# A change to a kernel

A Trainium2 kernel in Tile. Each change is traced through the code before it is run; then its result is given, and at the end why.

## The inputs

The reference program's inputs, by name, type and shape:

~~~text
x: float32 [3125, 256]
src: int32 [53125]
dst: int32 [53125]
edge_type_16: int32 [53125]
edge_weight: float32 [53125]
L0_gnn_thetas: float32 [3, 256, 256]
L0_gnn_phis: float32 [3, 256, 256]
L0_gnn_gammas: float32 [3, 256]
L0_gnn_betas: float32 [3, 256]
L1_gnn_basis1: float32 [8, 256, 256]
L1_gnn_att1: float32 [16, 8]
L1_gnn_root1: float32 [256, 256]
L1_gnn_bias1: float32 [256]
L1_gnn_ln1_g: float32 [256]
L1_gnn_ln1_b: float32 [256]
L1_gnn_basis2: float32 [8, 256, 256]
L1_gnn_att2: float32 [16, 8]
L1_gnn_root2: float32 [256, 256]
L1_gnn_bias2: float32 [256]
L1_gnn_ln2_g: float32 [256]
L1_gnn_ln2_b: float32 [256]
L2_gnn_W: float32 [256, 256]
L2_gnn_b: float32 [256]
L3_gnn_Wqkv: float32 [256, 768]
L3_gnn_bqkv: float32 [768]
L3_gnn_ln_attn_g: float32 [256]
L3_gnn_ln_attn_b: float32 [256]
L3_gnn_ln_res_g: float32 [256]
L3_gnn_ln_res_b: float32 [256]
L3_gnn_W_in: float32 [256, 1024]
L3_gnn_b_in: float32 [1024]
L3_gnn_W_out: float32 [1024, 256]
L3_gnn_b_out: float32 [256]
~~~

## The kernel

This version passes the check below. Parts that the changes do not touch are left out, as marked.

~~~python
from contextlib import ExitStack
import numpy as np
import concourse.bass as bass
import concourse.tile as tile
from concourse import mybir
from concourse._compat import with_exitstack
F32 = mybir.dt.float32
BF = mybir.dt.bfloat16
I32 = mybir.dt.int32
AF = mybir.ActivationFunctionType
OP = mybir.AluOpType
AX = mybir.AxisListType
PSUM = bass.MemoryType.PSUM
DRAM = bass.MemoryType.DRAM
N = 3125
E = 53125
D = 256
T = 25
KS = [42, 24, 22, 21, 20, 20, 19, 18, 18, 17, 17, 17, 16, 16, 15, 15, 14, 14, 14, 13, 13, 12, 11, 10, 9]
NRS = [128] * 24 + [53]
SO = [sum(KS[:j]) for j in range(T)]
# ... lines 22 to 25 left out
KP = [k + 1 for k in KS]
# ... lines 27 to 41 left out
    if (KP[_j], NRS[_j]) not in MOFF:
# ... lines 43 to 48 left out
        kp, o, w = KP[j], MOFF[(KP[j], NRS[j])], WID[j]
# ... lines 50 to 58 left out
def bc(t, free, off=0, parts=None):
    a = t if isinstance(t, bass.AP) else t[:]
    p = list(a.ap[0])
    if parts is not None:
        p = [p[0], parts]
    return bass.AP(tensor=a.tensor, offset=a.offset + off, ap=[p] + [list(f) for f in free])
class Kern:
    def __init__(self, tc, ins, out, stop=None):
        self.tc, self.nc, self.i, self.out, self.stop = tc, tc.nc, ins, out, stop
        self.done = False
    def gather(self, out, table, idx, axis=0):
        self.nc.gpsimd.indirect_dma_start(
            out=out, out_offset=None, in_=table,
            in_offset=bass.IndirectOffsetOnAxis(ap=idx, axis=axis))
# ... lines 73 to 80 left out
        self.pos = self.cst.tile([128, S], I32, name="pos_nm")
        self.mask = self.cst.tile([128, S], F32, name="mask_nm")
# ... lines 83 to 90 left out
        self.x1t = self.dr.tile([T * 128, 256], F32, name="x1t")
        self.h1t = self.dr.tile([T * 128, 256], F32, name="h1t")
        self.yt = self.dr.tile([T * 128, 256], F32, name="yt")
        self.qvt = self.dr.tile([T * 128, 512], F32, name="qvt")
        self.kt = self.dr.tile([T * 128, 256], F32, name="kt")
        self.fl = [self.dr.tile([3, 128 * KP[j]], F32, name=f"fl{j}") for j in range(T)]
        self.xpc = ExitStack()
        xpp = self.xpc.enter_context(tc.tile_pool(name="xpp", bufs=1, side="right"))
        self.xp = [xpp.tile([128, D], F32, name=f"xp{j}") for j in range(T)]
# ... lines 100 to 124 left out
        with tc.tile_pool(name="fin", bufs=1) as fp, tc.tile_pool(name="finp", bufs=1, space=PSUM) as fpp:
# ... lines 126 to 134 left out
    def dump(self, tiles, key):
        if self.stop != key:
            return False
        for j in range(T):
            nr = NRS[j]
            self.scatter(tiles[j][:nr], j)
        self.done = True
        return True
    def scatter(self, src, j):
        nr = NRS[j]
        self.nc.gpsimd.indirect_dma_start(
            out=self.out, out_offset=bass.IndirectOffsetOnAxis(ap=self.nperm[:nr, j:j + 1], axis=0),
            in_=src, in_offset=None)
# ... lines 148 to 151 left out
        self.ident = cst.tile([128, 128], F32, name="ident")
# ... lines 153 to 161 left out
        self.ones = cst.tile([128, 128], F32, name="ones")
# ... lines 163 to 168 left out
        self.iop = cst.tile([128, 1], F32, name="iop")
        nc.gpsimd.iota(self.iop, pattern=[[0, 1]], base=0, channel_multiplier=1,
                       allow_small_or_imprecise_dtypes=True)
# ... lines 172 to 179 left out
        wp = ctx.enter_context(tc.tile_pool(name="w0", bufs=1))
        self.w0 = [wp.tile([128, 2, 512], F32, name=f"w0_{l}") for l in range(3)]
# ... lines 182 to 186 left out
        with tc.tile_pool(name="w0l", bufs=2) as lp, tc.tile_pool(name="w0p", bufs=2, space=PSUM) as pp:
# ... lines 188 to 199 left out
    def pre(self, ctx):
        nc, tc = self.nc, self.tc
        p = ctx.enter_context(tc.tile_pool(name="pre", bufs=1))
        pp = ctx.enter_context(tc.tile_pool(name="prep", bufs=2, space=PSUM))
# ... lines 204 to 233 left out
        zt = p.tile([1, PADF * 3], F32, name="zt")
# ... lines 235 to 241 left out
            tp = p2.tile([128, 2, 128], F32, name="tp")
# ... lines 243 to 255 left out
            pq = p2.tile([128, 256], F32, name="pq")
# ... lines 257 to 268 left out
        ep = pp.tile([128, T], F32, name="ep", tag="sm")
        nc.tensor.matmul(ep, self.uincl, cnt, start=True, stop=False)
        nc.tensor.matmul(ep, self.ones, cum, start=False, stop=True)
# ... lines 272 to 286 left out
        nc.vector.tensor_tensor(oh, bc(pay, [[5, T], [0, 64]], off=2), bc(self.iocb, [[0, T], [1, 64]]), OP.is_equal)
# ... lines 288 to 297 left out
        bp = pp.tile([128, 64], F32, name="bp", tag="sm")
        nc.tensor.matmul(bp, self.ustr, rr, start=True, stop=False)
        nc.tensor.matmul(bp, tb, self.ltstr, start=False, stop=True)
# ... lines 301 to 334 left out
        nc.vector.tensor_copy(self.key, ip_s[:, 2])
        t0 = self.tabs[0]
# ... lines 337 to 352 stand in the diff
            nc.vector.scalar_tensor_tensor(kc, self.key, 3.0, self.kcb, OP.mult, OP.add)
            nc.vector.tensor_scalar(f[:, T:2 * T], kc, float(3 * PADF), None, OP.is_gt)
            with tc.tile_pool(name="chk", bufs=1) as cp:
# ... lines 356 to 386 left out
                ps = tp_.tile([128, 2, 128], F32, name="tp")
# ... lines 388 to 391 left out
        def fetch(j):
            K, nr = KS[j], NRS[j]
            blk = bp.tile([128, KS[0] + 1, 3], F32, name="blk")
            tot = (2 * PADF + E) * 3
            w = (K + 1) * 3
            view = self.etab[0:tot // w * w].rearrange("(a b) -> a b", b=w)
            self.gather(blk[:nr, :K + 1].rearrange("p a b -> p (a b)"), view, self.idxb[:nr, j:j + 1], axis=1)
            m = self.mask[:nr, SO[j]:SO[j] + K]
            nc.vector.tensor_scalar(m, self.ioc[:nr, :K], self.key[:nr, j:j + 1], float(K + 1), OP.add, OP.is_ge)
            d = bp.tile([128, KS[0]], F32, name="dsel")
# ... lines 402 to 430 stand in the diff
                et = ep.tile([16, 1024], F32, name="et16")
# ... lines 432 to 446 stand in the diff
            if l == 0:
                fetch(0)
# ... lines 449 to 472 stand in the diff
                        nc.vector.tensor_tensor(acc[:nr, :g], prev[:nr, :g, :256], t[:nr, :g, :256], OP.max)
                        if g < 4:
# ... lines 475 to 503 stand in the diff
            sc = st.tile([128, 2, 2], F32, name=f"sc{l}")
            ve = st.tile([128, 2], F32, name=f"ve{l}")
# ... lines 506 to 509 left out
            nc.vector.tensor_tensor(ve, mv[:, :, 0], sc[:, 0], OP.mult)
            nc.vector.tensor_tensor(sc[:, 1], self.bet[:, l], ve, OP.subtract)
            for c0 in range(0, N, 512):
# ... lines 513 to 550 stand in the diff
        mv = pool.tile([128, 2], F32, name="ln_mv", bufs=4)
        rs = pool.tile([128, 1], F32, name="ln_rs", bufs=4)
        nc.vector.bn_stats(st[:nr], u)
# ... lines 554 to 559 stand in the diff
        nc = self.nc
# ... lines 561 to 567 stand in the diff
        return t
    def L1(self, ctx):
        nc, tc = self.nc, self.tc
        wp = ctx.enter_context(tc.tile_pool(name="l1w", bufs=1))
        em = wp.tile([128, MTOT], F32, name="emask")
        nc.scalar.dma_start(em, self.i["emask"])
        basis, root, bias, lg, lb = [], [], [], [], []
        for li in (1, 2):
# ... lines 576 to 588 left out
        w2 = wp.tile([128, 2, 256], F32, name="w2")
        nc.scalar.dma_start(w2, self.i["L2_gnn_W"].rearrange("(k p) o -> p k o", p=128))
        rc = wp.tile([128, T], F32, name="rc")
        nc.vector.tensor_scalar(rc, self.key, 1.0, None, OP.add)
        self.dinv = self.cst.tile([128, T], F32, name="dinv")
# ... lines 594 to 604 stand in the diff
                K, kp, nr, nch, wd = KS[j], KP[j], NRS[j], NCH[j], WID[j]
                mv = wk.tile([128, mvw], F32, name="mv")
                o = MOFF[(kp, nr)]
                nc.vector.tensor_tensor(
                    mv[:, :nch * wd * 8].rearrange("p (c w b) -> p c w b", c=nch, w=wd),
                    bc(em, [[wd, nch], [1, wd], [0, 8]], off=o),
                    bc(self.coef, [[16, nch], [0, wd], [1, 8]], off=CO[j] * 16 + li * 8), OP.mult)
                halves = [(0, min(nr, 64))] + ([(64, nr)] if nr > 64 else [])
                zt = [zp_.tile([128, 2, 512], F32, name="z") for _ in halves]
# ... lines 614 to 623 stand in the diff
                    n0, n1 = WIN[j][c]
                    for q, (a, b) in enumerate(halves):
# ... lines 626 to 628 left out
                        for h in range(2):
                            off = (c * wd + s0 - n0) * 8
                            nc.tensor.matmul(zt[q][:, h, (s0 - a) * 8:(s1 - a) * 8], g[:, h * 128:(h + 1) * 128],
                                             mv[:, off:off + (s1 - s0) * 8],
# ... lines 633 to 673 stand in the diff
        wq = wp.tile([128, 2, 768], F32, name="wq")
        nc.scalar.dma_start(wq, self.i["L3_gnn_Wqkv"].rearrange("(k p) o -> p k o", p=128))
        bq = wp.tile([1, 768], F32, name="bq")
        nc.scalar.dma_start(bq, self.i["L3_gnn_bqkv"].rearrange("(a b) -> a b", a=1))
        b2 = self.bcl(wp, "b2", self.i["L2_gnn_b"])
        ag = self.bcl(wp, "ag", self.i["L3_gnn_ln_attn_g"])
        ab = self.bcl(wp, "ab", self.i["L3_gnn_ln_attn_b"])
# ... lines 681 to 686 left out
        bi = wp.tile([128, 8], F32, name="bi")
        with nc.allow_non_contiguous_dma(reason="small"):
# ... lines 689 to 701 stand in the diff
                    g = gp.tile([128, 4, 256], F32, name="g2")
                    for k in range(min(4, K - k0)):
# ... lines 704 to 798 stand in the diff
        NT = 25
        big = ctx.enter_context(tc.tile_pool(name="sb", bufs=1))
# ... lines 801 to 808 left out
        xs = big.tile([P, NT, 256], F32, name="s_x")
        nc.sync.dma_start(xs, self.i["x"].rearrange("(t p) d -> p t d", p=P))
        dr = ctx.enter_context(tc.tile_pool(name="sdr", bufs=1, space=DRAM))
        tab = dr.tile([N, 256], F32, name="s_tab")
        htab = dr.tile([N, 4096], F32, name="s_h")
        qvt = dr.tile([N, 768], F32, name="s_qkv")
        scd = dr.tile([E, 8], F32, name="s_sc")
        mtd = dr.tile([N, 8], F32, name="s_m")
        ps2 = ctx.enter_context(tc.tile_pool(name="sps", bufs=2, space=PSUM))
        sm = ctx.enter_context(tc.tile_pool(name="ssm", bufs=2))
        dinv = big.tile([P, NT], F32, name="s_dinv")
# ... lines 820 to 825 left out
        def segsum(acc, width, build):
            with tc.tile_pool(name="sgg", bufs=2) as g, tc.tile_pool(name="sg1", bufs=1) as g1:
# ... lines 828 to 843 left out
        with tc.tile_pool(name="sl0", bufs=1) as b0:
            with ExitStack() as c1:
# ... lines 846 to 852 left out
                for l in range(3):
# ... lines 854 to 886 left out
                    for k in range(2):
                        nc.scalar.activation(hT[:, k], aT[:, k], AF.Relu, bias=sc[:, 1, k:k + 1], scale=sc[:, 0, k:k + 1])
            for t in range(NT):
                tp = ps2.tile([128, 2, 128], F32, name="s_tp")
# ... lines 891 to 897 stand in the diff
        with tc.tile_pool(name="sl1", bufs=1) as b1:
            nc.vector.tensor_copy(hs, xs)
            for li in (1, 2):
                with tc.tile_pool(name="sl1w", bufs=1) as bw, tc.tile_pool(name="sl1k", bufs=1) as bk:
# ... lines 902 to 926 left out
                with tc.tile_pool(name="sl1p", bufs=1) as bw, tc.tile_pool(name="sl1q", bufs=2) as bk:
# ... lines 928 to 936 left out
                    for t in range(NT):
# ... lines 938 to 944 left out
                        nc.vector.tensor_tensor(o15, o15, acc[:, t, :256], OP.add)
                        nc.vector.tensor_scalar(o15, o15, cnt[:, t:t + 1], None, OP.mult)
# ... lines 947 to 959 stand in the diff
            w2 = bw.tile([128, 2, 256], F32, name="s_w2")
            nc.sync.dma_start(w2, self.i["L2_gnn_W"].rearrange("(k p) o -> p k o", p=128))
# ... lines 962 to 971 left out
            for t in range(NT):
                u = bk.tile([P, 256], F32, name="s_u")
# ... lines 974 to 980 stand in the diff
            bq = self.bcl(bw, "s_bq", self.i["L3_gnn_bqkv"])
            ag = self.bcl(bw, "s_ag", self.i["L3_gnn_ln_attn_g"])
# ... lines 983 to 989 stand in the diff
                trn(h, ht)
                qk = bk.tile([P, 768], F32, name="s_qk")
# ... lines 992 to 1010 left out
            with tc.tile_pool(name="s_m1", bufs=1) as mp:
# ... lines 1012 to 1044 left out
        with tc.tile_pool(name="sl4", bufs=1) as bw, tc.tile_pool(name="sl4k", bufs=2) as bk:
# ... lines 1046 to 1055 left out
            for t in range(NT):
                rs = bk.tile([P, 8], F32, name="s_rs")
                nc.vector.tensor_scalar(rs, acc[:, t, 256:], 1e-30, None, OP.max)
                nc.vector.reciprocal(rs, rs)
                xx = bk.tile([P, 256], F32, name="s_xx")
                nc.vector.tensor_tensor(xx.rearrange("p (h d) -> p h d", d=32), acc[:, t, :256].rearrange("p (h d) -> p h d", d=32),
# ... lines 1062 to 1068 stand in the diff
                nc.vector.tensor_tensor(xx, xx, bo[:P], OP.add)
                yt = bk.tile([128, 2, P], F32, name="s_yt")
                trn(y, yt)
                gt = bk.tile([128, 8, P], F32, name="s_gt")
                for f in range(8):
                    ps = ps2.tile([128, 512], F32, name="s_ps")
                    for k in range(2):
                        nc.tensor.matmul(ps[:, :P], win[:, k, f * 128:(f + 1) * 128], yt[:, k], start=(k == 0), stop=(k == 1))
                    nc.scalar.activation(gt[:, f], ps[:, :P], AF.Gelu, bias=bi[:, f:f + 1])
                ps = ps2.tile([128, 512], F32, name="s_ps")
# ... lines 1079 to 1085 stand in the diff
_INS = ['x', 'src', 'dst', 'edge_type_16', 'edge_weight', 'L0_gnn_thetas', 'L0_gnn_phis', 'L0_gnn_gammas',
        'L0_gnn_betas', 'L1_gnn_basis1', 'L1_gnn_att1', 'L1_gnn_root1', 'L1_gnn_bias1', 'L1_gnn_ln1_g', 'L1_gnn_ln1_b',
# ... lines 1088 to 1104 left out
~~~

## The check

Each version is built for the chip and then run in the instruction-level simulator with its race detector on. The run must end, and the outputs must be finite and agree with the reference within bounds. A version can fail by a data race, a semaphore race, a deadlock, NaN or inf, wrong values, a read of memory that it has not written, or a refusal by the build. The simulator fills memory that was never written with NaN and refuses most reads of bytes that still belong to an earlier tile. Tile gives a tile its slot at its first write; tiles of one tag take their slots in the order in which the code first writes them, while other ready work may be reordered; a deadlock over slots is found when the kernel is built.

## Change 1, to the kernel above

~~~diff
--- before.py
+++ after.py
@@ -337,16 +337,36 @@
         nc.sync.dma_start(t0[:1536].rearrange("(c p) d -> p c d", p=128), pt[:, :12])
         nc.scalar.dma_start(t0[1536:3072].rearrange("(c p) d -> p c d", p=128), pt[:, 12:24])
         nc.scalar.dma_start(t0[3072:3125], pt[:53, 24])
+    def spawn(self, gen):
+        self.pend.append(gen)
+    def tick(self, n=1):
+        for _ in range(n):
+            for g in list(self.pend):
+                try:
+                    next(g)
+                except StopIteration:
+                    self.pend.remove(g)
+    def drain(self):
+        while self.pend:
+            self.tick()
     def L0(self, ctx):
         nc, tc = self.nc, self.tc
         bp = ctx.enter_context(tc.tile_pool(name="l0b", bufs=3))
-        gp = ctx.enter_context(tc.tile_pool(name="l0g", bufs=12))
+        gp = ctx.enter_context(tc.tile_pool(name="l0g", bufs=9))
         wk = ctx.enter_context(tc.tile_pool(name="l0w", bufs=2))
         st = ctx.enter_context(tc.tile_pool(name="l0s", bufs=1))
         pq_ = ctx.enter_context(tc.tile_pool(name="l0pq", bufs=2, space=PSUM))
         tp_ = ctx.enter_context(tc.tile_pool(name="l0tp", bufs=2, space=PSUM))
         pp_ = ctx.enter_context(tc.tile_pool(name="l0pp", bufs=3, space=PSUM))
-        blks, sels = {}, {}
+        ep = ctx.enter_context(tc.tile_pool(name="emp", bufs=2))
+        eps_ = ctx.enter_context(tc.tile_pool(name="emps", bufs=1, space=PSUM))
+        self.pend = []
+        blks, sels, fls = {}, {}, {}
+        att = st.tile([16, 16], F32, name="att")
+        nc.scalar.dma_start(att[:, :8], self.i["L1_gnn_att1"])
+        nc.scalar.dma_start(att[:, 8:], self.i["L1_gnn_att2"])
+        is15 = st.tile([16, 1], F32, name="is15")
+        nc.vector.tensor_scalar(is15, self.iop[:16], 15.0, None, OP.is_equal)
         def checks():
             f = self.flg
             kc = st.tile([128, T], F32, name="kc")
@@ -402,29 +422,38 @@
             sel = bp.tile([128, KS[0]], I32, name="sel")
             nc.vector.scalar_tensor_tensor(d[:nr, :K], blk[:nr, :K, 0], self.nf[:nr, j:j + 1], m, OP.subtract, OP.mult)
             nc.vector.tensor_scalar(sel[:nr, :K], d[:nr, :K], self.nf[:nr, j:j + 1], None, OP.add)
+            blks[j], sels[j] = blk, sel
+        def fetch2(j):
+            K, nr, blk = KS[j], NRS[j], blks[j]
             nc.vector.tensor_tensor(self.flg[:nr, j:j + 1], blk[:nr, K:K + 1, 0], self.nf[:nr, j:j + 1], OP.not_equal)
-            blks[j], sels[j] = blk, sel
+            fl = bp.tile([128, 3, KP[0]], F32, name="fl")
+            if nr < 128:
+                nc.vector.memset(fl, 0.0)
+            nc.vector.tensor_scalar(fl[:nr, 0, K:K + 1], self.iop[:nr], float(128 * j), None, OP.add)
+            nc.vector.tensor_copy(fl[:nr, 1, :K + 1], blk[:nr, :K + 1, 1])
+            nc.vector.tensor_tensor(fl[:nr, 2, :K], blk[:nr, :K, 2], self.mask[:nr, SO[j]:SO[j] + K], OP.mult)
+            nc.vector.tensor_copy(fl[:nr, 2, K:K + 1], blk[:nr, K:K + 1, 2])
+            fls[j] = fl
         def fetch_x(j):
             nr = NRS[j]
             self.gather(self.xp[j][:nr], self.i["x"], self.nperm[:nr, j:j + 1])
+            yield
+            yield
             tp = tp_.tile([128, 2, 128], F32, name="tp")
             for k in range(2):
                 nc.tensor.transpose(tp[:, k, :nr], self.xp[j][:nr, k * 128:(k + 1) * 128], self.ident[:nr, :nr])
+            yield
             nc.scalar.copy(self.xT[:, :, j * 128:j * 128 + nr], tp[:, :, :nr])
-        ep = ctx.enter_context(tc.tile_pool(name="emp", bufs=2))
-        eps_ = ctx.enter_context(tc.tile_pool(name="emps", bufs=1, space=PSUM))
-        att = st.tile([16, 16], F32, name="att")
-        nc.scalar.dma_start(att[:, :8], self.i["L1_gnn_att1"])
-        nc.scalar.dma_start(att[:, 8:], self.i["L1_gnn_att2"])
-        is15 = st.tile([16, 1], F32, name="is15")
-        nc.vector.tensor_scalar(is15, self.iop[:16], 15.0, None, OP.is_equal)
         def emprep(j):
             kp, nch, nr = KP[j], NCH[j], NRS[j]
             fl = self.fl[j]
             ema = ep.tile([KP[0], 128], F32, name="ema")
             nc.sync.dma_start(ema[:nch], fl[0:1, :nch * 128].rearrange("o (c e) -> (o c) e", e=128))
+            yield
+            yield
             ps = eps_.tile([128, 512], F32, name="emps")
             nc.tensor.transpose(ps[:, :nch], ema[:nch], self.ident[:nch, :nch])
+            yield
             nc.vector.tensor_copy(self.emi[:, CO[j]:CO[j] + nch], ps[:, :nch])
             for c0 in range(0, nch, 8):
                 g = min(8, nch - c0)
@@ -432,15 +461,47 @@
                 ew = ep.tile([16, 1024], F32, name="ew16")
                 nc.sync.dma_start(et[:, :g * 128], fl[1, c0 * 128:(c0 + g) * 128].partition_broadcast(16))
                 nc.sync.dma_start(ew[:, :g * 128], fl[2, c0 * 128:(c0 + g) * 128].partition_broadcast(16))
+                yield
                 nc.vector.scalar_tensor_tensor(et[:, :g * 128], et[:, :g * 128], self.iop[:16], ew[:, :g * 128], OP.is_equal, OP.mult)
                 q0 = (-(c0 * 128) + kp - 1) % kp
                 m = (g * 128 - q0 + kp - 1) // kp
                 v = bc(et, [[kp, m]], off=q0)
                 nc.vector.tensor_scalar(v, v, is15, None, OP.add)
+                yield
                 ps = eps_.tile([128, 512], F32, name="emps")
                 for c in range(g):
                     nc.tensor.matmul(ps[:, c * 16:c * 16 + 16], et[:, c * 128:c * 128 + 128], att, start=True, stop=True)
                 nc.scalar.copy(self.coef[:, CO[j] + c0:CO[j] + c0 + g].rearrange("p c b -> p (c b)"), ps[:, :g * 16])
+        def epil(l, j, acc, stat):
+            K, nr = KS[j], NRS[j]
+            pq = pq_.tile([128, 512], F32, name="pq")
+            for k in range(2):
+                nc.tensor.matmul(pq[:nr], self.xT[:, k, j * 128:j * 128 + nr], self.w0[l][:, k, :], start=(k == 0), stop=(k == 1))
+            nc.vector.tensor_tensor(acc[:nr, 0:2], acc[:nr, 0:2], acc[:nr, 2:4], OP.max)
+            nc.vector.tensor_tensor(acc[:nr, 0], acc[:nr, 0], acc[:nr, 1], OP.max)
+            yield
+            nc.vector.tensor_tensor(acc[:nr, 0], acc[:nr, 0], pq[:nr, :256], OP.max)
+            nc.vector.tensor_tensor(acc[:nr, 1], acc[:nr, 0], pq[:nr, 256:], OP.add)
+            yield
+            tp = tp_.tile([128, 2, 128], F32, name="tp")
+            for k in range(2):
+                nc.tensor.transpose(tp[:, k, :nr], acc[:nr, 1, k * 128:(k + 1) * 128], self.ident[:nr, :nr])
+            nc.scalar.activation(self.xT[:, :, j * 128:j * 128 + nr], tp[:, :, :nr], AF.Relu)
+            yield
+            for k in range(2):
+                nc.vector.bn_stats(stat[:, k, j], self.xT[:, k, j * 128:j * 128 + nr])
+        def x1gen(j):
+            nr = NRS[j]
+            tp = tp_.tile([128, 2, 128], F32, name="tp")
+            for k in range(2):
+                nc.tensor.transpose(tp[:nr, k, :], self.xT[:, k, j * 128:j * 128 + nr], self.ident)
+            yield
+            u = wk.tile([128, 256], F32, name="ptl", bufs=4)
+            nc.vector.tensor_tensor(u[:nr], tp[:nr].rearrange("p a b -> p (a b)"), self.xp[j][:nr], OP.add)
+            yield from self.ln(wk, u[:nr], self.xp[j][:nr], nr)
+            nc.sync.dma_start(self.x1t[j * 128:j * 128 + nr], self.xp[j][:nr])
+            yield
+            yield from self.tr(tp_, self.xp[j], self.xT[:, :, j * 128:j * 128 + nr], nr)
         for l in range(3):
             stat = st.tile([128, 2, T, 6], F32, name=f"stat{l}")
             rl = 257 if l == 0 else 256
@@ -449,24 +510,23 @@
                 fetch(1)
             for j in range(T):
                 K, nr = KS[j], NRS[j]
-                acc = wk.tile([128, 4, 256], F32, name="acc")
-                chunks = [(k, min(4, K - k)) for k in range(0, K, 4)]
+                if l == 0:
+                    if j + 2 < T:
+                        fetch(j + 2)
+                    self.spawn(fetch_x(j))
+                    fetch2(j)
+                if l == 1:
+                    self.spawn(emprep(j))
+                acc = wk.tile([128, 4, 256], F32, name="acc", bufs=3)
                 prev = None
-                if l == 0:
-                    fl = bp.tile([128, 3, KP[0]], F32, name="fl")
-                    if nr < 128:
-                        nc.vector.memset(fl, 0.0)
-                    nc.vector.tensor_scalar(fl[:nr, 0, K:K + 1], self.iop[:nr], float(128 * j), None, OP.add)
-                    nc.vector.tensor_copy(fl[:nr, 1, :K + 1], blks[j][:nr, :K + 1, 1])
-                    nc.vector.tensor_tensor(fl[:nr, 2, :K], blks[j][:nr, :K, 2], self.mask[:nr, SO[j]:SO[j] + K], OP.mult)
-                    nc.vector.tensor_copy(fl[:nr, 2, K:K + 1], blks[j][:nr, K:K + 1, 2])
-                for ci, (k0, g) in enumerate(chunks):
+                for ci, k0 in enumerate(range(0, K, 4)):
+                    g = min(4, K - k0)
                     t = gp.tile([128, 4, 257], F32, name="g")
                     for k in range(g):
                         idx = sels[j][:nr, k0 + k:k0 + k + 1] if l == 0 else self.pos[:nr, SO[j] + k0 + k:SO[j] + k0 + k + 1]
                         self.gather(t[:nr, k, :rl], self.tabs[l][:N], idx)
                     if l == 0:
-                        nc.scalar.copy(fl[:nr, 0, k0:k0 + g], t[:nr, :g, 256])
+                        nc.scalar.copy(fls[j][:nr, 0, k0:k0 + g], t[:nr, :g, 256])
                     if ci == 0:
                         prev = t
                     elif ci == 1:
@@ -475,29 +535,14 @@
                             nc.vector.tensor_copy(acc[:nr, g:], prev[:nr, g:, :256])
                     else:
                         nc.vector.tensor_tensor(acc[:nr, :g], acc[:nr, :g], t[:nr, :g, :256], OP.max)
+                    self.tick()
                 if l == 0:
-                    nc.vector.tensor_copy(self.pos[:nr, SO[j]:SO[j] + K], fl[:nr, 0, :K])
-                    nc.sync.dma_start(self.fl[j].rearrange("d (p k) -> p d k", p=128), fl[:, :, :K + 1])
-                    fetch_x(j)
-                    if j + 2 < T:
-                        fetch(j + 2)
-                pq = pq_.tile([128, 512], F32, name="pq")
-                for k in range(2):
-                    nc.tensor.matmul(pq[:nr], self.xT[:, k, j * 128:j * 128 + nr], self.w0[l][:, k, :], start=(k == 0), stop=(k == 1))
-                nc.vector.tensor_tensor(acc[:nr, 0:2], acc[:nr, 0:2], acc[:nr, 2:4], OP.max)
-                nc.vector.tensor_tensor(acc[:nr, 0], acc[:nr, 0], acc[:nr, 1], OP.max)
-                nc.vector.tensor_tensor(acc[:nr, 0], acc[:nr, 0], pq[:nr, :256], OP.max)
-                nc.vector.tensor_tensor(acc[:nr, 1], acc[:nr, 0], pq[:nr, 256:], OP.add)
-                tp = tp_.tile([128, 2, 128], F32, name="tp")
-                for k in range(2):
-                    nc.tensor.transpose(tp[:, k, :nr], acc[:nr, 1, k * 128:(k + 1) * 128], self.ident[:nr, :nr])
-                nc.scalar.activation(self.xT[:, :, j * 128:j * 128 + nr], tp[:, :, :nr], AF.Relu)
-                for k in range(2):
-                    nc.vector.bn_stats(stat[:, k, j], self.xT[:, k, j * 128:j * 128 + nr])
-                if l == 1:
-                    emprep(j)
-                if l == 0 and j == 3:
-                    checks()
+                    nc.vector.tensor_copy(self.pos[:nr, SO[j]:SO[j] + K], fls[j][:nr, 0, :K])
+                    nc.sync.dma_start(self.fl[j].rearrange("d (p k) -> p d k", p=128), fls[j][:, :, :K + 1])
+                    if j == 3:
+                        checks()
+                self.spawn(epil(l, j, acc, stat))
+            self.drain()
             mv = st.tile([128, 2, 2], F32, name=f"mv{l}")
             for k in range(2):
                 nc.vector.bn_aggr(mv[:, k], stat[:, k].rearrange("p a b -> p (a b)"))
@@ -513,38 +558,20 @@
                 c1 = min(c0 + 512, N)
                 for k in range(2):
                     nc.scalar.activation(self.xT[:, k, c0:c1], self.xT[:, k, c0:c1], AF.Relu, bias=sc[:, 1, k:k + 1], scale=sc[:, 0, k:k + 1])
-                if l < 2:
-                    for j in range(c0 // 128, (c1 + 127) // 128):
-                        nr = NRS[j]
+                for j in range(c0 // 128, (c1 + 127) // 128):
+                    nr = NRS[j]
+                    if l < 2:
                         pq = pp_.tile([128, 256], F32, name="pp")
                         for k in range(2):
                             nc.tensor.matmul(pq[:nr], self.xT[:, k, j * 128:j * 128 + nr], self.w0[l + 1][:, k, :256], start=(k == 0), stop=(k == 1))
                         ptl = wk.tile([128, 256], F32, name="ptl", bufs=4)
                         nc.vector.tensor_copy(ptl[:nr], pq[:nr])
                         nc.sync.dma_start(self.tabs[l + 1][j * 128:j * 128 + nr], ptl[:nr])
-            if l == 2 and self.stop != "h02":
-                for j in range(T):
-                    nr = NRS[j]
-                    tp = tp_.tile([128, 2, 128], F32, name="tp")
-                    for k in range(2):
-                        nc.tensor.transpose(tp[:nr, k, :], self.xT[:, k, j * 128:j * 128 + nr], self.ident)
-                    u = wk.tile([128, 256], F32, name="ptl", bufs=4)
-                    nc.vector.tensor_tensor(u[:nr], tp[:nr].rearrange("p a b -> p (a b)"), self.xp[j][:nr], OP.add)
-                    self.ln(wk, u[:nr], self.xp[j][:nr], nr)
-                    nc.sync.dma_start(self.x1t[j * 128:j * 128 + nr], self.xp[j][:nr])
-                    self.tr(tp_, self.xp[j], self.xT[:, :, j * 128:j * 128 + nr], nr)
-                self.dump(self.xp, "x1")
-            if self.stop == f"h0{l}":
-                for j in range(T):
-                    nr = NRS[j]
-                    tp = tp_.tile([128, 2, 128], F32, name="tp")
-                    for k in range(2):
-                        nc.tensor.transpose(tp[:nr, k, :], self.xT[:, k, j * 128:j * 128 + nr], self.ident)
-                    o = wk.tile([128, 256], F32, name="ptl", bufs=4)
-                    nc.vector.tensor_copy(o[:nr], tp[:nr].rearrange("p a b -> p (a b)"))
-                    self.scatter(o[:nr], j)
-                self.done = True
-                return
+                    else:
+                        self.spawn(x1gen(j))
+                        self.tick()
+            self.drain()
+        self.dump(self.xp, "x1")
     def ln(self, pool, u, out, nr):
         nc = self.nc
         st = pool.tile([128, 6], F32, name="ln_st", bufs=4)
@@ -554,6 +581,7 @@
         nc.vector.bn_aggr(mv[:nr], st[:nr])
         nc.vector.tensor_scalar(rs[:nr], mv[:nr, 1:2], EPS, None, OP.add)
         nc.scalar.activation(rs[:nr], rs[:nr], AF.Sqrt)
+        yield
         nc.vector.reciprocal(rs[:nr], rs[:nr])
         nc.vector.tensor_scalar(out, u, mv[:nr, 0:1], rs[:nr], OP.subtract, OP.mult)
     def tr(self, psp, src, dst, nr, name="tp"):
@@ -561,7 +589,11 @@
         tp = psp.tile([128, 2, 128], F32, name=name)
         for k in range(2):
             nc.tensor.transpose(tp[:, k, :nr], src[:nr, k * 128:(k + 1) * 128], self.ident[:nr, :nr])
+        yield
         nc.scalar.copy(dst, tp[:, :, :nr])
+    def lnf(self, *a):
+        for _ in self.ln(*a):
+            pass
     def bcl(self, pool, name, ap):
         t = pool.tile([128, ap.shape[0]], F32, name=name)
         self.nc.scalar.dma_start(t, ap.partition_broadcast(128))
@@ -594,11 +626,53 @@
         nc.scalar.activation(self.dinv, rc, AF.Sqrt)
         nc.vector.reciprocal(self.dinv, self.dinv)
         nc.vector.reciprocal(rc, rc)
-        gp = ctx.enter_context(tc.tile_pool(name="l1g", bufs=20))
+        gp = ctx.enter_context(tc.tile_pool(name="l1g", bufs=24))
         wk = ctx.enter_context(tc.tile_pool(name="l1k", bufs=2))
         zp_ = ctx.enter_context(tc.tile_pool(name="l1z", bufs=2, space=PSUM))
         yp_ = ctx.enter_context(tc.tile_pool(name="l1y", bufs=1, space=PSUM))
         mvw = max(NCH[j] * WID[j] * 8 for j in range(T))
+        def epil(li, j, zt, zs, halves):
+            nr = NRS[j]
+            q = len(halves) - 1
+            self.evac(zs, zt, halves, q)
+            y2 = yp_.tile([128, 256], F32, name="y2")
+            for h in range(2):
+                nc.tensor.matmul(y2[:nr], self.xT[:, h, j * 128:j * 128 + nr], root[li][:, h], start=(h == 0), stop=False)
+            nc.tensor.matmul(y2[:nr], self.ones[0:1, :nr], bias[li], start=False, stop=True)
+            yield
+            yp = yp_.tile([128, 256], F32, name="yp")
+            for b in range(8):
+                for h in range(2):
+                    nc.tensor.matmul(yp[:nr], zs[:, h, b, :nr], basis[li][:, b, h, :], start=(b + h == 0), stop=(b + h == 8))
+                if b == 3:
+                    yield
+            yield
+            t = wk.tile([128, 256], F32, name="t")
+            nc.scalar.activation(t[:nr], yp[:nr], AF.Copy, scale=rc[:nr, j:j + 1])
+            u = wk.tile([128, 256], F32, name="u")
+            nc.vector.tensor_tensor(u[:nr], t[:nr], y2[:nr], OP.add)
+            yield from self.ln(wk, u[:nr], t[:nr], nr)
+            nc.vector.tensor_tensor(t[:nr], t[:nr], lg[li][:nr], OP.mult)
+            nc.vector.tensor_tensor(t[:nr], t[:nr], lb[li][:nr], OP.add)
+            if li == 0:
+                hh = wk.tile([128, 256], F32, name="hh")
+                nc.scalar.activation(hh[:nr], t[:nr], AF.Relu)
+                nc.sync.dma_start(self.h1t[j * 128:j * 128 + nr], hh[:nr])
+                yield
+                yield from self.tr(yp_, hh, self.xT[:, :, j * 128:j * 128 + nr], nr)
+            else:
+                nc.vector.scalar_tensor_tensor(u[:nr], t[:nr], 0.0, self.xp[j][:nr], OP.max, OP.add)
+                yield from self.ln(wk, u[:nr], self.xp[j][:nr], nr)
+                yield
+                xt = wk.tile([128, 2, 128], F32, name="xt")
+                yield from self.tr(yp_, self.xp[j], xt[:, :, :nr], nr)
+                yw = yp_.tile([128, 256], F32, name="yw")
+                for h in range(2):
+                    nc.tensor.matmul(yw[:nr], xt[:, h, :nr], w2[:, h], start=(h == 0), stop=(h == 1))
+                yield
+                hh = wk.tile([128, 256], F32, name="hh")
+                nc.scalar.activation(hh[:nr], yw[:nr], AF.Copy, scale=self.dinv[:nr, j:j + 1])
+                nc.sync.dma_start(self.yt[j * 128:j * 128 + nr], hh[:nr])
         for li in range(2):
             table = (self.x1t, self.h1t)[li]
             for j in range(T):
@@ -614,10 +688,6 @@
                 first = [True, True]
                 zs = wk.tile([128, 2, 8, 128], F32, name="zs")
                 done = 0
-                def evac(q):
-                    a, b = halves[q]
-                    for h in range(2):
-                        nc.scalar.copy(zs[:, h, :, a:b], bc(zt[q], [[1, 8], [8, b - a]], off=h * 512))
                 for c in range(nch):
                     g = gp.tile([128, 256], F32, name="gx")
                     self.gather(g, table[:N], self.emi[:, CO[j] + c:CO[j] + c + 1])
@@ -633,41 +703,17 @@
                                              start=first[q], stop=True, skip_group_check=True)
                         first[q] = False
                     if done == 0 and len(halves) == 2 and n1 >= 64 and (c + 1 == nch or WIN[j][c + 1][0] >= 64):
-                        evac(0)
+                        self.evac(zs, zt, halves, 0)
                         done = 1
-                evac(len(halves) - 1)
-                yp = yp_.tile([128, 256], F32, name="yp")
-                for b in range(8):
-                    for h in range(2):
-                        nc.tensor.matmul(yp[:nr], zs[:, h, b, :nr], basis[li][:, b, h, :], start=(b + h == 0), stop=(b + h == 8))
-                y2 = yp_.tile([128, 256], F32, name="y2")
-                for h in range(2):
-                    nc.tensor.matmul(y2[:nr], self.xT[:, h, j * 128:j * 128 + nr], root[li][:, h], start=(h == 0), stop=False)
-                nc.tensor.matmul(y2[:nr], self.ones[0:1, :nr], bias[li], start=False, stop=True)
-                t = wk.tile([128, 256], F32, name="t")
-                nc.scalar.activation(t[:nr], yp[:nr], AF.Copy, scale=rc[:nr, j:j + 1])
-                u = wk.tile([128, 256], F32, name="u")
-                nc.vector.tensor_tensor(u[:nr], t[:nr], y2[:nr], OP.add)
-                self.ln(wk, u[:nr], t[:nr], nr)
-                nc.vector.tensor_tensor(t[:nr], t[:nr], lg[li][:nr], OP.mult)
-                nc.vector.tensor_tensor(t[:nr], t[:nr], lb[li][:nr], OP.add)
-                if li == 0:
-                    hh = wk.tile([128, 256], F32, name="hh")
-                    nc.scalar.activation(hh[:nr], t[:nr], AF.Relu)
-                    nc.sync.dma_start(self.h1t[j * 128:j * 128 + nr], hh[:nr])
-                    self.tr(yp_, hh, self.xT[:, :, j * 128:j * 128 + nr], nr)
-                else:
-                    nc.vector.scalar_tensor_tensor(u[:nr], t[:nr], 0.0, self.xp[j][:nr], OP.max, OP.add)
-                    self.ln(wk, u[:nr], self.xp[j][:nr], nr)
-                    xt = wk.tile([128, 2, 128], F32, name="xt")
-                    self.tr(yp_, self.xp[j], xt[:, :, :nr], nr)
-                    yw = yp_.tile([128, 256], F32, name="yp")
-                    for h in range(2):
-                        nc.tensor.matmul(yw[:nr], xt[:, h, :nr], w2[:, h], start=(h == 0), stop=(h == 1))
-                    hh = wk.tile([128, 256], F32, name="hh")
-                    nc.scalar.activation(hh[:nr], yw[:nr], AF.Copy, scale=self.dinv[:nr, j:j + 1])
-                    nc.sync.dma_start(self.yt[j * 128:j * 128 + nr], hh[:nr])
+                    if c % 2 == 1:
+                        self.tick()
+                self.spawn(epil(li, j, zt, zs, halves))
+            self.drain()
         self.dump(self.xp, "x2")
+    def evac(self, zs, zt, halves, q):
+        a, b = halves[q]
+        for h in range(2):
+            self.nc.scalar.copy(zs[:, h, :, a:b], bc(zt[q], [[1, 8], [8, b - a]], off=h * 512))
     def L23(self, ctx):
         nc, tc = self.nc, self.tc
         wp = ctx.enter_context(tc.tile_pool(name="l3w", bufs=1))
@@ -689,13 +735,39 @@
             nc.scalar.dma_start(bi, self.i["L3_gnn_b_in"].rearrange("(k p) -> p k", p=128))
         bo = wp.tile([1, 256], F32, name="bo")
         nc.scalar.dma_start(bo, self.i["L3_gnn_b_out"].rearrange("(a b) -> a b", a=1))
+        self.pend = []
         with ExitStack() as c1:
             gp = c1.enter_context(tc.tile_pool(name="l2g", bufs=10))
             wk = c1.enter_context(tc.tile_pool(name="l2k", bufs=3))
             pp = c1.enter_context(tc.tile_pool(name="l2p", bufs=2, space=PSUM))
+            def epil2(j, acc):
+                nr = NRS[j]
+                u = wk.tile([128, 256], F32, name="u")
+                nc.vector.scalar_tensor_tensor(u[:nr], acc[:nr], self.dinv[:nr, j:j + 1], b2[:nr], OP.mult, OP.add)
+                nc.vector.scalar_tensor_tensor(u[:nr], u[:nr], 0.0, self.xp[j][:nr], OP.max, OP.add)
+                yield from self.ln(wk, u[:nr], self.xp[j][:nr], nr)
+                h = wk.tile([128, 256], F32, name="h")
+                yield from self.ln(wk, self.xp[j][:nr], h[:nr], nr)
+                nc.vector.tensor_tensor(h[:nr], h[:nr], ag[:nr], OP.mult)
+                nc.vector.tensor_tensor(h[:nr], h[:nr], ab[:nr], OP.add)
+                yield
+                ht = wk.tile([128, 2, 128], F32, name="ht")
+                yield from self.tr(pp, h, ht[:, :, :nr], nr)
+                qp = pp.tile([128, 768], F32, name="qp")
+                for a, b in ((0, 512), (512, 768)):
+                    for k in range(2):
+                        nc.tensor.matmul(qp[:nr, a:b], ht[:, k, :nr], wq[:, k, a:b], start=(k == 0), stop=False)
+                    nc.tensor.matmul(qp[:nr, a:b], self.ones[0:1, :nr], bq[:, a:b], start=False, stop=True)
+                yield
+                qs = wk.tile([128, 768], F32, name="qs")
+                nc.scalar.activation(qs[:nr, :256], qp[:nr, :256], AF.Copy, scale=1.0 / 16.0)
+                nc.scalar.copy(qs[:nr, 256:512], qp[:nr, 512:])
+                nc.scalar.copy(qs[:nr, 512:], qp[:nr, 256:512])
+                nc.sync.dma_start(self.qvt[j * 128:j * 128 + nr], qs[:nr, :512])
+                nc.sync.dma_start(self.kt[j * 128:j * 128 + nr], qs[:nr, 512:])
             for j in range(T):
                 K, nr = KS[j], NRS[j]
-                acc = wk.tile([128, 256], F32, name="acc")
+                acc = wk.tile([128, 256], F32, name="acc", bufs=4)
                 nc.sync.dma_start(acc[:nr], self.yt[j * 128:j * 128 + nr])
                 nc.vector.tensor_scalar(acc[:nr], acc[:nr], 2.0, None, OP.mult)
                 for k0 in range(0, K, 4):
@@ -704,95 +776,94 @@
                         s = SO[j] + k0 + k
                         self.gather(g[:nr, k], self.yt[:N], self.pos[:nr, s:s + 1])
                         nc.vector.scalar_tensor_tensor(acc[:nr], g[:nr, k], self.mask[:nr, s:s + 1], acc[:nr], OP.mult, OP.add)
-                u = wk.tile([128, 256], F32, name="u")
-                nc.vector.scalar_tensor_tensor(u[:nr], acc[:nr], self.dinv[:nr, j:j + 1], b2[:nr], OP.mult, OP.add)
-                nc.vector.scalar_tensor_tensor(u[:nr], u[:nr], 0.0, self.xp[j][:nr], OP.max, OP.add)
-                self.ln(wk, u[:nr], self.xp[j][:nr], nr)
-                h = wk.tile([128, 256], F32, name="h")
-                self.ln(wk, self.xp[j][:nr], h[:nr], nr)
-                nc.vector.tensor_tensor(h[:nr], h[:nr], ag[:nr], OP.mult)
-                nc.vector.tensor_tensor(h[:nr], h[:nr], ab[:nr], OP.add)
-                ht = wk.tile([128, 2, 128], F32, name="ht")
-                self.tr(pp, h, ht[:, :, :nr], nr)
-                qp = pp.tile([128, 768], F32, name="qp")
-                for a, b in ((0, 512), (512, 768)):
-                    for k in range(2):
-                        nc.tensor.matmul(qp[:nr, a:b], ht[:, k, :nr], wq[:, k, a:b], start=(k == 0), stop=False)
-                    nc.tensor.matmul(qp[:nr, a:b], self.ones[0:1, :nr], bq[:, a:b], start=False, stop=True)
-                qs = wk.tile([128, 768], F32, name="qs")
-                nc.scalar.activation(qs[:nr, :256], qp[:nr, :256], AF.Copy, scale=1.0 / 16.0)
-                nc.scalar.copy(qs[:nr, 256:512], qp[:nr, 512:])
-                nc.scalar.copy(qs[:nr, 512:], qp[:nr, 256:512])
-                nc.sync.dma_start(self.qvt[j * 128:j * 128 + nr], qs[:nr, :512])
-                nc.sync.dma_start(self.kt[j * 128:j * 128 + nr], qs[:nr, 512:])
+                    self.tick()
+                self.spawn(epil2(j, acc))
+            self.drain()
             if self.dump(self.xp, "x3"):
                 return
         gp = ctx.enter_context(tc.tile_pool(name="l3g", bufs=12))
         wk = ctx.enter_context(tc.tile_pool(name="l3k", bufs=2))
         pp = ctx.enter_context(tc.tile_pool(name="l3p", bufs=1, space=PSUM))
-        for j in range(T):
+        def score(own, vw, st, k0, gn, sc, nr):
+            pr = wk.tile([128, 4, 256], F32, name="pr", bufs=3)
+            nc.vector.tensor_tensor(pr[:nr, :gn], bc(vw, [[st, gn], [1, 256]], parts=nr), bc(own, [[0, gn], [1, 256]], off=512, parts=nr), OP.mult)
+            nc.vector.tensor_reduce(sc[:nr, k0:k0 + gn], pr[:nr, :gn].rearrange("p g (h d) -> p g h d", d=32), AX.X, OP.add)
+        def epil3(j, sc, mb, groups):
             K, nr = KS[j], NRS[j]
-            own = wk.tile([128, 768], F32, name="own")
-            nc.sync.dma_start(own[:nr, :512], self.qvt[j * 128:j * 128 + nr])
-            nc.sync.dma_start(own[:nr, 512:], self.kt[j * 128:j * 128 + nr])
-            mb = wk.tile([128, KS[0]], F32, name="mb")
-            nc.vector.tensor_scalar(mb[:nr, :K], self.mask[:nr, SO[j]:SO[j] + K], 1e30, -1e30, OP.mult, OP.add)
-            sc = wk.tile([128, KP[0], 8], F32, name="sc")
-            groups = []
-            for k0 in list(range(0, K, 4)) + [K]:
-                gn = min(4, K - k0) if k0 < K else 1
-                if k0 < K:
-                    g = gp.tile([128, 4, 512], F32, name="g3")
-                    for k in range(gn):
-                        s = SO[j] + k0 + k
-                        self.gather(g[:nr, k], self.qvt[:N], self.pos[:nr, s:s + 1])
-                    vw, st = g, 512
-                else:
-                    vw, st = own, 768
-                groups.append((vw, st, k0, gn))
-                pr = wk.tile([128, 4, 256], F32, name="pr", bufs=3)
-                nc.vector.tensor_tensor(pr[:nr, :gn], bc(vw, [[st, gn], [1, 256]], parts=nr), bc(own, [[0, gn], [1, 256]], off=512, parts=nr), OP.mult)
-                nc.vector.tensor_reduce(sc[:nr, k0:k0 + gn], pr[:nr, :gn].rearrange("p g (h d) -> p g h d", d=32), AX.X, OP.add)
             nc.vector.tensor_tensor(sc[:nr, :K], sc[:nr, :K], bc(mb, [[1, K], [0, 8]], parts=nr), OP.add)
             m = wk.tile([128, 3, 8], F32, name="m")
             nc.vector.tensor_reduce(m[:nr, 0], sc[:nr, :K + 1].rearrange("p k h -> p h k"), AX.X, OP.max)
             nc.vector.tensor_tensor(sc[:nr, :K + 1], sc[:nr, :K + 1], bc(m, [[0, K + 1], [1, 8]], parts=nr), OP.subtract)
             nc.scalar.activation(sc[:nr, :K + 1], sc[:nr, :K + 1], AF.Exp)
+            yield
             nc.vector.tensor_reduce(m[:nr, 1], sc[:nr, :K + 1].rearrange("p k h -> p h k"), AX.X, OP.add)
             nc.vector.reciprocal(m[:nr, 2], m[:nr, 1])
-            ap_ = pp.tile([128, 256], F32, name="ap")
-            for vw, st, k0, gn in groups:
+            ap_ = pp.tile([128, 256], F32, name="ap", bufs=2)
+            for gi, (vw, st, k0, gn) in enumerate(groups):
                 pr = wk.tile([128, 4, 256], F32, name="pr", bufs=3)
                 nc.vector.tensor_tensor(pr[:nr, :gn].rearrange("p g (h d) -> p g h d", d=32),
                                         bc(vw, [[st, gn], [32, 8], [1, 32]], off=256, parts=nr),
                                         bc(sc, [[8, gn], [1, 8], [0, 32]], off=k0 * 8, parts=nr), OP.mult)
                 for k in range(gn):
-                    nc.tensor.matmul(ap_[:nr], self.ident[:nr, :nr], pr[:nr, k], start=(k0 + k == 0), stop=(k0 + k == K))
-            xx = wk.tile([128, 256], F32, name="xx")
+                    nc.tensor.matmul(ap_[:nr], self.ident[:nr, :nr], pr[:nr, k], start=(gi == 0 and k == 0),
+                                     stop=(gi == len(groups) - 1 and k == gn - 1))
+                if gi % 2 == 1:
+                    yield
+            yield
+            xx = wk.tile([128, 256], F32, name="xx", bufs=3)
             nc.vector.tensor_tensor(xx[:nr].rearrange("p (h d) -> p h d", d=32), ap_[:nr].rearrange("p (h d) -> p h d", d=32),
                                     bc(m, [[1, 8], [0, 32]], off=16, parts=nr), OP.mult)
             nc.vector.tensor_tensor(xx[:nr], xx[:nr], self.xp[j][:nr], OP.add)
-            y = wk.tile([128, 256], F32, name="y")
-            self.ln(wk, xx[:nr], y[:nr], nr)
+            y = wk.tile([128, 256], F32, name="y", bufs=3)
+            yield from self.ln(wk, xx[:nr], y[:nr], nr)
             nc.vector.tensor_tensor(y[:nr], y[:nr], rg[:nr], OP.mult)
             nc.vector.tensor_tensor(y[:nr], y[:nr], rb[:nr], OP.add)
             nc.vector.tensor_tensor(xx[:nr], xx[:nr], self.xp[j][:nr], OP.add)
+            yield
             yt = wk.tile([128, 2, 128], F32, name="yt")
-            self.tr(pp, y, yt[:, :, :nr], nr)
+            yield from self.tr(pp, y, yt[:, :, :nr], nr)
             hp = pp.tile([128, 8, 128], F32, name="hp")
             gt = wk.tile([128, 8, 128], F32, name="gt")
             for f in range(8):
                 for k in range(2):
                     nc.tensor.matmul(hp[:, f, :nr], win[:, k, f * 128:(f + 1) * 128], yt[:, k, :nr], start=(k == 0), stop=(k == 1))
+                if f == 3:
+                    yield
+            yield
+            for f in range(8):
                 nc.scalar.activation(gt[:, f, :nr], hp[:, f, :nr], AF.Gelu, bias=bi[:, f:f + 1])
+            yield
             op = pp.tile([128, 256], F32, name="op")
             for f in range(8):
                 nc.tensor.matmul(op[:nr], gt[:, f, :nr], wout[:, f], start=(f == 0), stop=False)
             nc.tensor.matmul(op[:nr], self.ones[0:1, :nr], bo, start=False, stop=True)
+            yield
             nc.vector.tensor_tensor(y[:nr], op[:nr], xx[:nr], OP.add)
             fo = wk.tile([128, 256], F32, name="fo")
-            self.ln(wk, y[:nr], fo[:nr], nr)
+            yield from self.ln(wk, y[:nr], fo[:nr], nr)
+            yield
             self.scatter(fo[:nr], j)
+        for j in range(T):
+            K, nr = KS[j], NRS[j]
+            own = wk.tile([128, 768], F32, name="own", bufs=3)
+            nc.sync.dma_start(own[:nr, :512], self.qvt[j * 128:j * 128 + nr])
+            nc.sync.dma_start(own[:nr, 512:], self.kt[j * 128:j * 128 + nr])
+            mb = wk.tile([128, KS[0]], F32, name="mb", bufs=3)
+            nc.vector.tensor_scalar(mb[:nr, :K], self.mask[:nr, SO[j]:SO[j] + K], 1e30, -1e30, OP.mult, OP.add)
+            sc = wk.tile([128, KP[0], 8], F32, name="sc", bufs=3)
+            groups = [(own, 768, K, 1)]
+            score(own, own, 768, K, 1, sc, nr)
+            for k0 in range(0, K, 4):
+                gn = min(4, K - k0)
+                g = gp.tile([128, 4, 512], F32, name="g3")
+                for k in range(gn):
+                    s = SO[j] + k0 + k
+                    self.gather(g[:nr, k], self.qvt[:N], self.pos[:nr, s:s + 1])
+                groups.append((g, 2048 // 4, k0, gn))
+                score(own, g, 512, k0, gn, sc, nr)
+                self.tick()
+            self.spawn(epil3(j, sc, mb, groups))
+        self.drain()
     def slow(self, ctx):
         nc, tc = self.nc, self.tc
         P, C = EP, EC
@@ -891,7 +962,7 @@
                 for k in range(2):
                     nc.tensor.transpose(tp[:P, k], hT[:, k, t * P:(t + 1) * P], self.ident)
                 nc.vector.tensor_tensor(xs[:, t], xs[:, t], tp[:P].rearrange("p a b -> p (a b)"), OP.add)
-                self.ln(sm, xs[:, t], xs[:, t], P)
+                self.lnf(sm, xs[:, t], xs[:, t], P)
         big2 = ctx.enter_context(tc.tile_pool(name="sb2", bufs=1))
         hs = big2.tile([P, NT, 256], F32, name="s_hs")
         acc = big2.tile([P, NT, 264], F32, name="s_acc")
@@ -947,13 +1018,13 @@
                         nc.vector.tensor_tensor(o15, o15, ps[:P, :256], OP.add)
                         nc.vector.tensor_tensor(o15, o15, bias[:P], OP.add)
                         nc.vector.tensor_tensor(o15, o15, hs[:, t], OP.add)
-                        self.ln(bk, o15, o15, P)
+                        self.lnf(bk, o15, o15, P)
                         nc.vector.tensor_tensor(o15, o15, lg[:P], OP.mult)
                         nc.vector.tensor_tensor(o15, o15, lb[:P], OP.add)
                         nc.vector.tensor_scalar(hs[:, t], o15, 0.0, None, OP.max)
             for t in range(NT):
                 nc.vector.tensor_tensor(xs[:, t], xs[:, t], hs[:, t], OP.add)
-                self.ln(sm, xs[:, t], xs[:, t], P)
+                self.lnf(sm, xs[:, t], xs[:, t], P)
         def gather_tab(g, c, ix, fx, msg):
             self.gather(msg, tab[:], ix[:, 0:1])
         with tc.tile_pool(name="sl2", bufs=1) as bw, tc.tile_pool(name="sl2k", bufs=2) as bk:
@@ -974,7 +1045,7 @@
                 nc.vector.tensor_tensor(u, hs[:, t], acc[:, t, :256], OP.add)
                 nc.vector.scalar_tensor_tensor(u, u, dinv[:, t:t + 1], b2[:P], OP.mult, OP.add)
                 nc.vector.scalar_tensor_tensor(u, u, 0.0, xs[:, t], OP.max, OP.add)
-                self.ln(bk, u, xs[:, t], P)
+                self.lnf(bk, u, xs[:, t], P)
         with tc.tile_pool(name="sl3", bufs=1) as bw, tc.tile_pool(name="sl3k", bufs=2) as bk:
             wq = bw.tile([128, 2, 768], F32, name="s_wq")
             nc.sync.dma_start(wq, self.i["L3_gnn_Wqkv"].rearrange("(k p) o -> p k o", p=128))
@@ -983,7 +1054,7 @@
             ab = self.bcl(bw, "s_ab", self.i["L3_gnn_ln_attn_b"])
             for t in range(NT):
                 h = bk.tile([P, 256], F32, name="s_u")
-                self.ln(bk, xs[:, t], h, P)
+                self.lnf(bk, xs[:, t], h, P)
                 nc.vector.tensor_tensor(h, h, ag[:P], OP.mult)
                 nc.vector.tensor_tensor(h, h, ab[:P], OP.add)
                 ht = bk.tile([128, 2, P], F32, name="s_ht")
@@ -1062,7 +1133,7 @@
                                         bc(rs, [[1, 8], [0, 32]]), OP.mult)
                 nc.vector.tensor_tensor(xx, xx, xs[:, t], OP.add)
                 y = bk.tile([P, 256], F32, name="s_y")
-                self.ln(bk, xx, y, P)
+                self.lnf(bk, xx, y, P)
                 nc.vector.tensor_tensor(y, y, rg[:P], OP.mult)
                 nc.vector.tensor_tensor(y, y, rb[:P], OP.add)
                 nc.vector.tensor_tensor(xx, xx, xs[:, t], OP.add)
@@ -1079,7 +1150,7 @@
                 for f in range(8):
                     nc.tensor.matmul(ps[:P, :256], gt[:, f], wout[:, f], start=(f == 0), stop=(f == 7))
                 nc.vector.tensor_tensor(xx, xx, ps[:P, :256], OP.add)
-                self.ln(bk, xx, y, P)
+                self.lnf(bk, xx, y, P)
                 nc.sync.dma_start(self.out[t * P:(t + 1) * P], y)
 def emit(tc, ins, out, stop=None):
     Kern(tc, ins, out, stop).run()
~~~

### Trace

1. Hunks, in order.
   - `spawn`/`tick`/`drain`: a round-robin over generators in `self.pend`, oldest first.
   - L0 head: `l0g` goes from 12 to 9 buffers; `emp`, `emps`, `att` and `is15` move up.
   - `fetch` is split: `fetch2` writes `flg` and `fl` (tag in `l0b`, 3 buffers). `fetch_x` and `emprep` become generators (tags `tp`, `ema`, `et16`, `ew16`, `emps`).
   - New `epil` (L0) and `x1gen`: tags `pq`, `tp`, `ptl`; `acc` now has 3 buffers.
   - L0 loop: `fetch(j + 2)` comes earlier, with one tick per 4-neighbour chunk.
   - `ln` and `tr` yield; `lnf` runs `ln` to its end.
   - L1: `l1g` goes from 20 to 24; `epil` is deferred, `evac` becomes a method, and `yw` gets its own PSUM tag.
   - L2: `epil2`, `acc` with 4 buffers. L3: `score`, `epil3`, own group first, `ap` with 2 buffers, `own`/`mb`/`sc`/`xx`/`y` with 3.
   - Slow path: `ln` becomes `lnf`.

2. PSUM. L0: `pq` 2, `tp` 2, `pp` 3, `emps` 1, 8 banks as before. L1: `z` is 4096 B, so 2 x 2 = 4, plus `y2`, `yp`, `tp`, `yw` = 8. L2: `tp` 2 and `qp` 2 x 2 = 6. L3: `ap` 2, `tp` 1, `hp` 2, `op` 1 = 6. The Trainium skill's PSUM page gives 8 banks of 2 KiB per partition, so these pools fit.

3. L0, `fetch`. At trip j, `blk` and `sel` of j, j+1 and j+2 are live: 3 of 3. The slot for j+2 belonged to j-1, last read by `fetch2(j - 1)` and the gathers of j-1, all earlier. `flg` is now written in `fetch2`; the part of `checks` that might read it is left out.

4. L0, does `epil` read `xT` before `fetch_x` fills it? `fetch_x` needs four resumptions. At j=24, K=9 gives chunks 0, 4, 8 and so 3 ticks. The next tick is in `drain`: `fetch_x(24)` stands earlier in `pend` and runs `nc.scalar.copy(self.xT...` before `epil(0, 24, ...)` issues its first matmul. j=23 (K=10, 3 ticks) behaves alike in the first tick of j=24. Closed by the list order.

5. `emprep` with one `emps` buffer. With 4 ticks between tiles, `emprep(j+1)` has transposed into `emps` but not copied when `emprep(j)` asks for its next `emps`. The new tile must wait for `nc.vector.tensor_copy(self.emi[...], ps[:, :nch])`, which comes later in the code. That copy needs only its own transposes, so it is ready work that may go first. No cycle.

6. `x1gen`. One is spawned per tick. A `tp` is held from its first step to its second, another from the fourth to the fifth. Older generators run first, so at most two are live, against 2 buffers. Closed.

7. L1. `epil(li, j)` evacuates the second half at the c=1 tick of j+1. Full tiles have nch = kp, at least 11 chunks of 128 edges and at most about 12 nodes each, so the second `z` of j+1 is first needed at c=5 or later; the first half was evacuated inline. `zs` (2 buffers) is finished after three ticks, and a full tile gives at least 5.
   The tail: j=24 has 530 edges, 5 chunks, 2 ticks. In `drain`, `epil(24)` then writes `y2` before `epil(23)` reads its own. That read needs only `yp(23)`, whose matmuls stand ahead. A wait, not a cycle.

8. L2. `g2` is consumed in its own chunk. `acc` of j is read in the first step of `epil2`, at the first tick of j+1, with 4 buffers. `qp` and `ht` pass between steps in order, and the gathers read `yt`, not `qvt` or `kt`. No fault.

9. L3, first trip. K=42, so `range(0, K, 4)` gives 11 groups. `gp` is `l3g` with `bufs=12` and all `g3` tiles share a tag. Each is appended to `groups` and must survive until `epil3` multiplies by its V half: `bc(vw, [[st, gn], [32, 8], [1, 32]], off=256, parts=nr)`. After j=0, 11 of 12 slots are held. Every tick of this trip found `pend` empty, since `self.spawn(epil3(j, sc, mb, groups))` comes after the loop.

10. L3, second trip, K=24. At k0=0 `g3(1,0)` takes the twelfth slot, `score` runs, and the tick resumes `epil3(0)` for its first step. That step ends at the `yield` after `AF.Exp`, so no V half has been read and no `g3` is released.
    At k0=4 the gather of `g3(1,1)` needs a slot. All twelve are held: eleven by j=0 and one by `g3(1,0)`, which waits for `epil3(1)`. The first to become free is `g3(0,0)`, at group index 1 (index 0 is `own`), in `epil3(0)`'s second step. In the code that step comes in the tick after this gather and its `score`.

11. Can that second step go ahead as ready work, as in steps 5 and 7? The tag `pr` decides. `score` for k0=4 allocates `pr = wk.tile([128, 4, 256], F32, name="pr", bufs=3)` and first writes it with `nc.vector.tensor_tensor(pr[:nr, :gn], bc(vw, ...), ...)`, which reads `g3(1,1)`. Only afterwards does the tick run `epil3(0)`, which allocates from the same `wk` under the same name `pr` and first writes those tiles for groups 0 and 1.
    Tiles of one tag are first written in code order, so `epil3(0)`'s `pr` tiles must follow the one for `g3(1,1)`. The circle is:
    - the gather into `g3(1,1)` waits for the release of `g3(0,0)`;
    - that release waits for `epil3(0)`'s `pr` write of group index 1;
    - that write waits its turn behind the `pr` of `score` for `g3(1,1)`;
    - that write reads the gathered `g3(1,1)`.

12. Could any member be relieved? Free `pr` buffers do not help, since it is the order of first writes that binds. The `own` group frees no `g3`. No g of j=0 can go earlier, because every V product writes a `pr`. The old code consumed the groups of j before the gathers of j+1, with at most 11 of 12 held. The circle holds on every schedule.

13. Remaining places. `st` is 512 in `(g, 2048 // 4, k0, gn)`, matching the `g3` row; `own` keeps 768. The `ap` flags start at gi=0, k=0 and stop at the last group's last k. L3 growth is `own` 3072, `sc` 1376, `mb` 192 (168 padded to 32), `xx` 1024 and `y` 1024, 6688 bytes; the total cannot be formed because the surrounding pools are left out. `lnf` preserves the old order in the slow path.

14. Weighing. The overlaps of L0, L1 and L2 resolve, since each delayed reader is independent of the blocked writer. L3 pairs a held pool of 12 with a `pr` tag shared by producer and delayed consumer, and closes a circle at j=1, k0=4. It needs no data and should show when the kernel is built. The unformed L3 space total is the lesser risk. The forecast is a deadlock over slots.

Verdict before the run: it deadlocks (chance of passing: 4 in 100).

### Result

The version deadlocked.

~~~text
DeadlockException: Deadlock detected!
Tile own_21499 (needed by I-21500, InstDMACopy from kernel.py::849) is waiting for a slot of tag 'own' (without tag= or offset=, a tile's tag is its name) of pool 'l3k' (bufs=3); all of that tag's slots are held by own_20952, own_21131, own_21301.
Tile g3_21161 (needed by I-21164, InstDMACopy from kernel.py::70) is waiting for a slot of tag 'g3' (without tag= or offset=, a tile's tag is its name) of pool 'l3g' (bufs=12); all of that tag's slots are held by g3_20961, g3_20977, g3_20993, g3_21009, g3_21025, g3_21041, g3_21057, g3_21073, g3_21089, g3_21105, g3_21121, g3_21140.
Tile mb_21740 (needed by I-21741, InstTensorScalarPtr from kernel.py::852) is waiting for a slot of tag 'mb' (without tag= or offset=, a tile's tag is its name) of pool 'l3k' (bufs=3); all of that tag's slots are held by mb_21134, mb_21304, mb_21502.
If the tiles on a line above must be live at the same time, raise bufs= for their tag or give some of them another tag.
  line 1172, in kernel: with tile.TileContext(nc) as tc:
~~~

## Trying a fix

Steps 9 to 11 found this fault. g3_21161 is step 10's g3(1,1): the first eleven holders, g3_20961 to g3_21105, are those of j=0, and g3_21121 or g3_21140 leaves one extra name, which shows the order is best counted as twelve held. The own and mb waits follow.

~~~diff
--- before.py
+++ after.py
@@ -786,5 +786,5 @@
         pp = ctx.enter_context(tc.tile_pool(name="l3p", bufs=1, space=PSUM))
         def score(own, vw, st, k0, gn, sc, nr):
-            pr = wk.tile([128, 4, 256], F32, name="pr", bufs=3)
+            pr = wk.tile([128, 4, 256], F32, name="pr", bufs=1)
             nc.vector.tensor_tensor(pr[:nr, :gn], bc(vw, [[st, gn], [1, 256]], parts=nr), bc(own, [[0, gn], [1, 256]], off=512, parts=nr), OP.mult)
             nc.vector.tensor_reduce(sc[:nr, k0:k0 + gn], pr[:nr, :gn].rearrange("p g (h d) -> p g h d", d=32), AX.X, OP.add)
@@ -801,5 +801,5 @@
             ap_ = pp.tile([128, 256], F32, name="ap", bufs=2)
             for gi, (vw, st, k0, gn) in enumerate(groups):
-                pr = wk.tile([128, 4, 256], F32, name="pr", bufs=3)
+                pr = wk.tile([128, 4, 256], F32, name="pv", bufs=2)
                 nc.vector.tensor_tensor(pr[:nr, :gn].rearrange("p g (h d) -> p g h d", d=32),
                                         bc(vw, [[st, gn], [32, 8], [1, 32]], off=256, parts=nr),
~~~

The V products no longer take their turn behind the score product that reads g3(1,1). They need only tiles of j=0, so g3(0,0) can be released, and a tile's groups number at most 11 against 12 slots. One pr and two pv buffers keep the old 12288 bytes. Here the shorter rings only add waits, since each product is consumed by the reduce or the matmuls right behind it. The risks left are the unformed space total of L3 and values that the deadlock hid. Chance of passing: 82 in 100.

The patched version passed the check.

The build now completes and the check passes, so parting `pr` from `pv` cures the fault; it was not run on a chip. The delayed epilogue and every `g3` buffer stay. The three product buffers that `score` and the V products shared are now one for `score` and two for the V products; no run tested the new tag apart from these smaller counts. The cause miscounts "g3_20961 to g3_21105", which is ten: `g3_21121` is the eleventh tile of j=0 and `g3_21140` is g3(1,0), so no name is extra. The forecast's "at most 11" holds for `g3` groups; with `own`, j=0 has 12.

## Why change 1 failed

The deciding rule is the one stated with the check: tiles of one tag take their slots in the order in which the code first writes them, while other ready work may be reordered. The message names no `pr`, but the run that changed only the `pr` tiles bears the link out. Before the change, the V products of j stood in the code ahead of the gathers of j+1, so the same shared tag could not close a circle.

On a chip. The build stops while the instructions are being ordered, so no program exists and nothing reaches a chip.

The trace in hindsight. Steps 9 to 11 decided it: eleven slots plus one, then the shared `pr` tag. The waits on `own` and `mb` are tiles j=3 and j=4 piling up behind the same circle: `own_20952` waits for the second step of `epil3` of j=0, and `mb_21134` for the first step of `epil3` of j=1, which needs the scores of the blocked gather. Step 12 holds too: more `pr` buffers would not have helped, while a second tag does. The patched version passed with the same byte total for these tiles, which settles the doubt about L3 space in step 13. It leaves the L0, L1 and L2 code of steps 3 to 8 unchanged, so step 7's tick cadence ran to its end as well. Step 3 left `checks` open because its lines are left out; the pass shows no fault there.

To carry over. When a tile's consumer is moved into a generator resumed during the next tile's loads, count the slots held at each load and check whether the step releasing one stands before it in the code. Where no slot is free and that step stands after, check whether it waits, through data, a slot or its turn in a shared tag, for anything that depends on the blocked load. If it does not, and no fixed engine order, barrier, pool boundary or control-flow block puts it behind the load, it may go first as ready work.
